# A change to a kernel

A Trainium2 kernel in raw Bass. Each change is traced through the code before it is run; then its result is given, and at the end why.

## The inputs

From the reference program:

~~~python
kernel_name = 'mk_xattn_seq_d1_seqx_r4_71cd49'
_drawn_inputs = setup_inputs
def setup_inputs(seed: int=0):
    np.random.seed(seed)
    _w = jnp.asarray
    def _rec_inputs():
        import jax
        import jax.numpy as jnp
        _rk = jax.random.key(seed)
        x = -0.000125 + 0.9999 * jax.random.normal(jax.random.fold_in(_rk, 1), (16, 112, 512), jnp.float32)
        _lenS = 112 - jax.random.randint(jax.random.fold_in(_rk, 7), (16,), 0, max(1, 112 // 4) + 1, jnp.int32)
        _lenS2 = 375 - jax.random.randint(jax.random.fold_in(_rk, 8), (16,), 0, max(1, 375 // 4) + 1, jnp.int32)
        _ctx_1024P = jax.random.normal(jax.random.fold_in(_rk, 11), (16, 16, 256), jnp.float32)
        _ctx_1024c = jax.random.dirichlet(jax.random.fold_in(_rk, 511), 0.3 * jnp.ones((16,), jnp.float32), (16, 375))
        _ctx_1024t = jnp.einsum('bsk,bkd->bsd', _ctx_1024c, _ctx_1024P)
        _ctx_1024t = _ctx_1024t * jax.lax.rsqrt(jnp.mean(jnp.square(_ctx_1024t)) + 1e-12) * 0.953939
        ctx_1024 = 4.13588e-05 + 0.999923 * (_ctx_1024t + 0.3 * jax.random.normal(jax.random.fold_in(_rk, 611), (16, 375, 256), jnp.float32))
        return (x, ctx_1024)
    x, ctx_1024 = _rec_inputs()
    def _L0_xattn_setup():
        import jax, jax.numpy as jnp
        import numpy as np
        EPS = 1e-06
        def _rmsnorm(x, w):
            var = jnp.mean(jnp.square(x), axis=-1, keepdims=True)
            return x * jax.lax.rsqrt(var + EPS) * w
        key = jax.random.key(seed)
        ks = jax.random.split(key, 6)
        B, N, M = (4, 1024, 512)
        d_model, memory_dim = (512, 256)
        hidden_states = jax.random.normal(ks[0], (B, N, d_model), dtype=jnp.float32)
        memory = jax.random.normal(ks[1], (B, M, memory_dim), dtype=jnp.float32)
        W_mem = jax.random.normal(ks[2], (d_model, memory_dim), dtype=jnp.float32) / np.sqrt(memory_dim)
        W_gate = jax.random.normal(ks[3], (d_model, 2 * d_model), dtype=jnp.float32) / np.sqrt(2 * d_model)
        b_gate = jax.random.normal(ks[4], (d_model,), dtype=jnp.float32) * 0.01
        norm_w = jnp.ones((d_model,), dtype=jnp.float32)
        return {'hidden_states': hidden_states, 'memory': memory, 'W_mem': W_mem, 'W_gate': W_gate, 'b_gate': b_gate, 'norm_w': norm_w}
    _L0_xattn_all = _L0_xattn_setup()
    _L0_xattn_in = {k: v for k, v in _L0_xattn_all.items() if k in ('W_mem', 'W_gate', 'b_gate', 'norm_w')}
    del _L0_xattn_all
    return {'x': x, 'ctx_1024': ctx_1024, 'L0_xattn_W_mem': _L0_xattn_in['W_mem'], 'L0_xattn_W_gate': _L0_xattn_in['W_gate'], 'L0_xattn_b_gate': _L0_xattn_in['b_gate'], 'L0_xattn_norm_w': _L0_xattn_in['norm_w']}
def setup_inputs(seed=0):
    import zlib
    import numpy as np
    out = dict(_drawn_inputs(seed))
    spreads = {'L0_xattn_norm_w': (1.0, 0.2)}
    factors = {'L0_xattn_b_gate': 50.776}
    for name, (base, spread) in spreads.items():
        noise = np.random.default_rng([zlib.crc32(name.encode()), seed]).standard_normal(out[name].shape)
        drawn = base * np.exp(spread * noise) if base else spread * noise
        out[name] = jnp.asarray(drawn.astype(out[name].dtype))
    for name, factor in factors.items():
        out[name] = (out[name] * factor).astype(out[name].dtype)
    return out
~~~

## The kernel

This version passes the check below.

~~~python
from contextlib import ExitStack
import concourse.bass as bass
from concourse import mybir
ALU = mybir.AluOpType
ACT = mybir.ActivationFunctionType
AX = mybir.AxisListType
F32 = mybir.dt.float32
F32R = mybir.dt.float32r
P = 128
B, N, M, D, E = 16, 112, 375, 512, 256
GROUP = 4
G = B // GROUP
NG = GROUP * N
KD, KE = D // P, E // P
MT = -(-M // P)
MROWS = [min(P, M - P * t) for t in range(MT)]
SCORE_SCALE = float(D) ** -0.5
EPS = 1e-6
def build(nc: bass.Bass, xT, memT, memN, w_mem, w_memT, w_gateT, vecs, outT):
    with ExitStack() as ctx:
        def sb(name, shape, dt=F32):
            return ctx.enter_context(nc.sbuf_tensor(name, shape, dt))
        def bank(name):
            return ctx.enter_context(nc.psum_tensor(name, [P, 512], F32))
        def sem(name):
            return ctx.enter_context(nc.semaphore(name))
        x = sb("x", [P, G, KD, NG])
        x_hi = sb("x_hi", [P, G, KD, NG], F32R)
        x_lo = sb("x_lo", [P, G, KD, NG], F32R)
        wq = sb("wq", [P, KD, E])
        wq_hi = sb("wq_hi", [P, KD, E], F32R)
        wq_lo = sb("wq_lo", [P, KD, E], F32R)
        wc = sb("wc", [P, KE, D])
        wc_hi = sb("wc_hi", [P, KE, D], F32R)
        wc_lo = sb("wc_lo", [P, KE, D], F32R)
        wg = sb("wg", [P, 2 * KD, D])
        wg_hi = sb("wg_hi", [P, KD, D], F32R)
        wg_lo = sb("wg_lo", [P, KD, D], F32R)
        ww_hi = sb("ww_hi", [P, KE, D], F32R)
        ww_lo = sb("ww_lo", [P, KE, D], F32R)
        bw = sb("bw", [P, 2 * KD])
        half_b = sb("half_b", [P, KD])
        ident = sb("ident", [N, N])
        mean_of = sb("mean_of", [P, P])
        mem_t = sb("mem_t", [P, GROUP, KE * M])
        mem_n = sb("mem_n", [P, GROUP, MT * E])
        qT = sb("qT", [P, KE, NG])
        neg_max = sb("neg_max", [P, 2])
        row_sum = sb("row_sum", [P, 2])
        row_inv = sb("row_inv", [P, 2])
        probs = sb("probs", [P, 2, M])
        probsT = sb("probsT", [P, 2, MT * N])
        aT_hi = sb("aT_hi", [P, 2, KE, NG], F32R)
        aT_lo = sb("aT_lo", [P, 2, KE, NG], F32R)
        gated = sb("gated", [P, 2, NG])
        squares = sb("squares", [P, 2, NG])
        sq_sum = sb("sq_sum", [P, NG])
        rstd = sb("rstd", [P, NG])
        eps = sb("eps", [P, 1])
        p_scores = bank("p_scores")
        p_probsT = bank("p_probsT")
        p_aT = bank("p_aT")
        p_q = bank("p_q")
        p_logit = [bank("p_logit0"), bank("p_logit1")]
        p_ctx = [bank("p_ctx0"), bank("p_ctx1")]
        ld_x = [sem(f"ld_x{g}") for g in range(G)]
        ld_wq, ld_wc, ld_wg1, ld_wg2, ld_bw = (sem(n) for n in ("ld_wq", "ld_wc", "ld_wg1", "ld_wg2", "ld_bw"))
        ld_memT = [sem(f"ld_memT{j}") for j in range(GROUP)]
        ld_memN = [sem(f"ld_memN{j}") for j in range(GROUP)]
        stored = sem("stored")
        zeroed, consts, bias_halved = sem("zeroed"), sem("consts"), sem("bias_halved")
        x0_hi, x0_lo, xs_hi, xs_lo = sem("x0_hi"), sem("x0_lo"), sem("xs_hi"), sem("xs_lo")
        wq_hi_ok, wq_lo_ok = sem("wq_hi_ok"), sem("wq_lo_ok")
        wc_hi_ok, wc_lo_ok = sem("wc_hi_ok"), sem("wc_lo_ok")
        wg_hi_ok, wg_lo_ok = sem("wg_hi_ok"), sem("wg_lo_ok")
        ww_made, ww_hi_ok, ww_lo_ok = sem("ww_made"), sem("ww_hi_ok"), sem("ww_lo_ok")
        q_made, q_ready = sem("q_made"), sem("q_ready")
        scores_made, max_made, exp_made, inv_made, probs_ready = (
            sem(n) for n in ("scores_made", "max_made", "exp_made", "inv_made", "probs_ready"))
        probsT_made, probsT_ready = sem("probsT_made"), sem("probsT_ready")
        aT_made, aT_hi_ready, aT_lo_ready = sem("aT_made"), sem("aT_hi_ready"), sem("aT_lo_ready")
        logit_made, ctx_made, tanh_made, gated_made, fused_made, sq_made = (
            sem(n) for n in ("logit_made", "ctx_made", "tanh_made", "gated_made", "fused_made", "sq_made"))
        sq_added = sem("sq_added")
        sq_sum_made, mean_made, rms_made, rstd_made, out_made = (
            sem(n) for n in ("sq_sum_made", "mean_made", "rms_made", "rstd_made", "out_made"))
        def f32(ap):
            return ap.bitcast(F32)
        block = ctx.enter_context(nc.Block())
        @block.sync
        def _(sp):
            def load_memory(b, j):
                sp.dma_start(mem_t[:, j, :], memT[b]).then_inc(ld_memT[j], 16)
                sp.dma_start(mem_n[:, j, :], memN[b]).then_inc(ld_memN[j], 16)
            sp.dma_start(wq[:, :, :], w_mem).then_inc(ld_wq, 16)
            sp.dma_start(x[:, 0], xT[0]).then_inc(ld_x[0], 16)
            load_memory(0, 0)
            sp.dma_start(wg[:, KD:], w_gateT[:, KD:]).then_inc(ld_wg2, 16)
            load_memory(1, 1)
            sp.dma_start(x[:, 1], xT[1]).then_inc(ld_x[1], 16)
            load_memory(2, 2)
            sp.dma_start(wg[:, 0:KD], w_gateT[:, 0:KD]).then_inc(ld_wg1, 16)
            load_memory(3, 3)
            sp.dma_start(wc[:, :, :], w_memT).then_inc(ld_wc, 16)
            sp.dma_start(bw[:, :], vecs).then_inc(ld_bw, 16)
            for g in range(2, G):
                sp.dma_start(x[:, g], xT[g]).then_inc(ld_x[g], 16)
            with sp.Fori(1, G) as g:
                for j in range(GROUP):
                    sp.wait_ge(aT_made, GROUP * g + (j - GROUP + 1))
                    load_memory(GROUP * g + j, j)
            with sp.Fori(0, G) as g:
                for c in range(KD):
                    sp.wait_ge(out_made, KD * g + c + 1)
                    sp.dma_start(outT[g, :, c], x[:, g, c]).then_inc(stored, 16)
            sp.wait_ge(stored, 16 * G * KD)
        @block.tensor
        def _(pe):
            def three(out, w_hi, w_lo, m_hi, m_lo, first, last):
                pe.matmul(out, w_hi, m_hi, start=first, stop=False)
                pe.matmul(out, w_lo, m_hi, start=False, stop=False)
                return pe.matmul(out, w_hi, m_lo, start=False, stop=last)
            def project_q(g):
                for e in range(KE):
                    if e:
                        pe.wait_ge(q_ready, KE * g + e)
                    for k in range(KD):
                        if e == 0:
                            split_x(g, k)
                        mm = three(p_q[:, 0:NG], wq_hi[:, k, e * P:(e + 1) * P], wq_lo[:, k, e * P:(e + 1) * P],
                                   x_hi[:, g, k], x_lo[:, g, k], k == 0, k == KD - 1)
                    mm.then_inc(q_made, 1)
            def split_x(g, k):
                if isinstance(g, int) and g == 0:
                    pe.wait_ge(x0_hi, k + 1)
                    pe.wait_ge(x0_lo, k + 1)
                elif k == 0:
                    pe.wait_ge(xs_lo, g)
            def score(b, j):
                pe.wait_ge(ld_memT[j], 16 * (b // GROUP + 1) if isinstance(b, int) else b * 4 + (16 - 4 * j))
                for e in range(KE):
                    mm = pe.matmul(p_scores[0:N, 0:M], qT[:, e, j * N:(j + 1) * N],
                                   mem_t[:, j, e * M:(e + 1) * M], start=(e == 0), stop=(e == KE - 1))
                mm.then_inc(scores_made, 1)
            def transpose_probs(b, j):
                pe.wait_ge(probs_ready, b + 1)
                for t in range(MT):
                    mm = pe.transpose(p_probsT[0:MROWS[t], t * N:(t + 1) * N],
                                      probs[0:N, j % 2, t * P:t * P + MROWS[t]], ident[:, :])
                mm.then_inc(probsT_made, 1)
            def attend(b, j):
                pe.wait_ge(probsT_ready, b + 1)
                pe.wait_ge(ld_memN[j], 16 * (b // GROUP + 1) if isinstance(b, int) else b * 4 + (16 - 4 * j))
                for e in range(KE):
                    for t in range(MT):
                        mm = pe.matmul(p_aT[:, e * N:(e + 1) * N],
                                       mem_n[0:MROWS[t], j, t * E + e * P:t * E + (e + 1) * P],
                                       probsT[0:MROWS[t], j % 2, t * N:(t + 1) * N],
                                       start=(t == 0), stop=(t == MT - 1))
                mm.then_inc(aT_made, 1)
            def logits_from_x(g, c, ks=range(KD)):
                for k in ks:
                    mm = three(p_logit[c % 2][:, 0:NG], wg_hi[:, k, c * P:(c + 1) * P],
                               wg_lo[:, k, c * P:(c + 1) * P], x_hi[:, g, k], x_lo[:, g, k], k == 0, False)
                return mm
            def logits_from_a(g, c, par):
                for e in range(KE):
                    mm = three(p_logit[c % 2][:, 0:NG], ww_hi[:, e, c * P:(c + 1) * P],
                               ww_lo[:, e, c * P:(c + 1) * P], aT_hi[:, par, e], aT_lo[:, par, e],
                               False, e == KE - 1)
                mm.then_inc(logit_made, 1)
            def context(g, c, par):
                for e in range(KE):
                    mm = three(p_ctx[c % 2][:, 0:NG], wc_hi[:, e, c * P:(c + 1) * P],
                               wc_lo[:, e, c * P:(c + 1) * P], aT_hi[:, par, e], aT_lo[:, par, e],
                               e == 0, e == KE - 1)
                mm.then_inc(ctx_made, 1)
            def mean_square(g):
                pe.wait_ge(sq_sum_made, g + 1)
                pe.matmul(p_logit[1][:, 0:NG], mean_of[:, :], sq_sum[:, :], start=True, stop=True).then_inc(mean_made, 1)
            pe.wait_ge(wq_hi_ok, 1)
            pe.wait_ge(wq_lo_ok, 1)
            project_q(0)
            for j in range(GROUP):
                if j == 0:
                    pe.wait_ge(q_ready, KE)
                else:
                    pe.wait_ge(exp_made, j)
                score(j, j)
                if j == 0:
                    pe.wait_ge(ld_wg2, 16)
                    for e in range(KE):
                        for k in range(KD):
                            mm = pe.matmul(p_ctx[e][:, 0:D], wq[:, k, e * P:(e + 1) * P], wg[:, KD + k],
                                           start=(k == 0), stop=(k == KD - 1))
                        mm.then_inc(ww_made, 1)
                    pe.wait_ge(consts, 2)
                transpose_probs(j, j)
                if j == GROUP - 1:
                    pe.wait_ge(wg_lo_ok, KD)
                    logits_from_x(0, 0)
                if j:
                    pe.wait_ge(aT_lo_ready, j)
                attend(j, j)
            pe.wait_ge(wc_lo_ok, KE)
            pe.wait_ge(ww_lo_ok, KE)
            with pe.Fori(1, G) as g:
                par = (g + 1) % 2
                for j in range(GROUP):
                    b = GROUP * g + j
                    if j == 0:
                        project_q(g)
                        pe.wait_ge(aT_lo_ready, GROUP * g)
                        logits_from_a(g - 1, j, par)
                        pe.wait_ge(q_ready, KE * g + KE)
                        score(b, j)
                        context(g - 1, j, par)
                        logits_from_x(g - 1, 1, range(0, KD // 2))
                        transpose_probs(b, j)
                        logits_from_x(g - 1, 1, range(KD // 2, KD))
                    else:
                        pe.wait_ge(exp_made, b)
                        score(b, j)
                        logits_from_a(g - 1, j, par)
                        if j >= 2:
                            pe.wait_ge(gated_made, KD * g + (j - 1 - KD))
                        context(g - 1, j, par)
                        transpose_probs(b, j)
                        pe.wait_ge(tanh_made, KD * g + (j - KD))
                        if j < GROUP - 1:
                            logits_from_x(g - 1, j + 1)
                        else:
                            logits_from_x(g, 0)
                    pe.wait_ge(aT_lo_ready, b)
                    attend(b, j)
                mean_square(g - 1)
            pe.wait_ge(aT_lo_ready, B)
            par = (G - 1) % 2
            for c in range(KD):
                logits_from_a(G - 1, c, par)
                if c >= 2:
                    pe.wait_ge(gated_made, KD * (G - 1) + c - 1)
                context(G - 1, c, par)
                if c < KD - 1:
                    if c == 0:
                        pe.wait_ge(rms_made, G - 1)
                    else:
                        pe.wait_ge(tanh_made, KD * (G - 1) + c)
                    logits_from_x(G - 1, c + 1)
            mean_square(G - 1)
        @block.scalar
        def _(act):
            def exponentials(b, j):
                act.wait_ge(max_made, b + 1)
                nc.scalar.activation(probs[0:N, j % 2], p_scores[0:N, 0:M], ACT.Exp, bias=neg_max[0:N, j % 2:j % 2 + 1],
                                     accum_out=row_sum[0:N, j % 2:j % 2 + 1]).then_inc(exp_made, 1)
            def read_q(g):
                for e in range(KE):
                    act.wait_ge(q_made, KE * g + e + 1)
                    nc.scalar.activation(qT[:, e], p_q[:, 0:NG], ACT.Copy, scale=SCORE_SCALE).then_inc(q_ready, 1)
            def high_a(b, j, par):
                act.wait_ge(aT_made, b + 1)
                nc.scalar.activation(aT_hi[:, par, :, j * N:(j + 1) * N],
                                     p_aT[:, 0:KE * N].rearrange("p (e n) -> p e n", e=KE),
                                     ACT.Copy).then_inc(aT_hi_ready, 1)
            def tanh(g, c):
                act.wait_ge(logit_made, KD * g + c + 1)
                nc.scalar.activation(gated[:, c % 2], p_logit[c % 2][:, 0:NG], ACT.Tanh, bias=half_b[:, c:c + 1],
                                     scale=0.5).then_inc(tanh_made, 1)
            def square(g, c):
                act.wait_ge(fused_made, KD * g + c + 1)
                nc.scalar.activation(squares[:, c % 2], x[:, g, c], ACT.Square).then_inc(sq_made, 1)
            def root(g):
                act.wait_ge(mean_made, g + 1)
                nc.scalar.activation(rstd[:, :], p_logit[1][:, 0:NG], ACT.Sqrt, bias=eps[:, 0:1]).then_inc(rms_made, 1)
            act.wait_ge(ld_wq, 16)
            nc.scalar.activation(wq_hi[:, :, :], wq[:, :, :], ACT.Copy).then_inc(wq_hi_ok, 1)
            act.wait_ge(ld_x[0], 16)
            for k in range(KD):
                nc.scalar.activation(x_hi[:, 0, k], x[:, 0, k], ACT.Copy).then_inc(x0_hi, 1)
            read_q(0)
            exponentials(0, 0)
            for e in range(KE):
                act.wait_ge(ww_made, e + 1)
                nc.scalar.activation(ww_hi[:, e], p_ctx[e][:, 0:D], ACT.Copy).then_inc(ww_hi_ok, 1)
            high_a(0, 0, 0)
            for j in range(1, GROUP):
                exponentials(j, j)
                if j == 1:
                    act.wait_ge(ld_wg1, 16)
                    for k in range(KD):
                        nc.scalar.activation(wg_hi[:, k], wg[:, k], ACT.Copy).then_inc(wg_hi_ok, 1)
                if j == 2:
                    act.wait_ge(ld_wc, 16)
                    for e in range(KE):
                        nc.scalar.activation(wc_hi[:, e], wc[:, e], ACT.Copy, scale=0.5).then_inc(wc_hi_ok, 1)
                high_a(j, j, 0)
            act.wait_ge(bias_halved, 2)
            with act.Fori(1, G) as g:
                for j in range(GROUP):
                    b = GROUP * g + j
                    if j == 0:
                        read_q(g)
                        tanh(g - 1, j)
                        exponentials(b, j)
                    else:
                        exponentials(b, j)
                        tanh(g - 1, j)
                    high_a(b, j, g % 2)
                    square(g - 1, j)
                root(g - 1)
            for c in range(KD):
                tanh(G - 1, c)
                square(G - 1, c)
            root(G - 1)
        @block.vector
        def _(dve):
            def low(out, whole, high, ready, done):
                if ready is not None:
                    dve.wait_ge(*ready)
                nc.vector.tensor_tensor(out, whole, f32(high), ALU.subtract).then_inc(done, 1)
            def neg_row_max(b, j):
                dve.wait_ge(scores_made, b + 1)
                nc.vector.tensor_reduce(neg_max[0:N, j % 2:j % 2 + 1], p_scores[0:N, 0:M], AX.X, ALU.max,
                                        negate=True).then_inc(max_made, 1)
            def normalise(b, j):
                dve.wait_ge(exp_made, b + 1)
                nc.vector.reciprocal(row_inv[0:N, j % 2:j % 2 + 1], row_sum[0:N, j % 2:j % 2 + 1]).then_inc(inv_made, 1)
                dve.wait_ge(inv_made, b + 1)
                nc.vector.tensor_scalar(probs[0:N, j % 2], probs[0:N, j % 2], row_inv[0:N, j % 2:j % 2 + 1], None,
                                        ALU.mult).then_inc(probs_ready, 1)
            def read_probsT(b, j):
                dve.wait_ge(probsT_made, b + 1)
                full = (MT - 1) * N
                nc.vector.tensor_copy(probsT[:, j % 2, 0:full], p_probsT[:, 0:full])
                nc.vector.tensor_copy(probsT[0:MROWS[-1], j % 2, full:], p_probsT[0:MROWS[-1], full:MT * N])\
                    .then_inc(probsT_ready, 1)
            def low_a(b, j, par):
                dve.wait_ge(aT_hi_ready, b + 1)
                low(aT_lo[:, par, :, j * N:(j + 1) * N], p_aT[:, 0:KE * N].rearrange("p (e n) -> p e n", e=KE),
                    aT_hi[:, par, :, j * N:(j + 1) * N], None, aT_lo_ready)
            def gate_context(g, c):
                dve.wait_ge(tanh_made, KD * g + c + 1)
                dve.wait_ge(ctx_made, KD * g + c + 1)
                nc.vector.scalar_tensor_tensor(out=gated[:, c % 2], in0=gated[:, c % 2], scalar=1.0,
                                               in1=p_ctx[c % 2][:, 0:NG], op0=ALU.add, op1=ALU.mult)\
                    .then_inc(gated_made, 1)
            def outputs(g):
                dve.wait_ge(rms_made, g + 1)
                nc.vector.reciprocal(rstd[:, :], rstd[:, :]).then_inc(rstd_made, 1)
                dve.wait_ge(rstd_made, g + 1)
                for c in range(KD):
                    nc.vector.scalar_tensor_tensor(out=x[:, g, c], in0=x[:, g, c], scalar=bw[:, KD + c:KD + c + 1],
                                                   in1=rstd[:, :], op0=ALU.mult, op1=ALU.mult).then_inc(out_made, 1)
            dve.wait_ge(wq_hi_ok, 1)
            low(wq_lo[:, :, :], wq[:, :, :], wq_hi[:, :, :], None, wq_lo_ok)
            for k in range(KD):
                low(x_lo[:, 0, k], x[:, 0, k], x_hi[:, 0, k], (x0_hi, k + 1), x0_lo)
            neg_row_max(0, 0)
            normalise(0, 0)
            read_probsT(0, 0)
            for e in range(KE):
                low(ww_lo[:, e], p_ctx[e][:, 0:D], ww_hi[:, e], (ww_hi_ok, e + 1), ww_lo_ok)
            low_a(0, 0, 0)
            for j in range(1, GROUP):
                neg_row_max(j, j)
                normalise(j, j)
                if j == 2:
                    for k in range(KD):
                        low(wg_lo[:, k], wg[:, k], wg_hi[:, k], (wg_hi_ok, k + 1), wg_lo_ok)
                read_probsT(j, j)
                low_a(j, j, 0)
            for e in range(KE):
                dve.wait_ge(wc_hi_ok, e + 1)
                nc.vector.scalar_tensor_tensor(out=wc_lo[:, e], in0=wc[:, e], scalar=0.5, in1=f32(wc_hi[:, e]),
                                               op0=ALU.mult, op1=ALU.subtract).then_inc(wc_lo_ok, 1)
            dve.wait_ge(ld_bw, 16)
            nc.vector.tensor_scalar(half_b[:, :], bw[:, 0:KD], 0.5, None, ALU.mult).then_inc(bias_halved, 1)
            nc.vector.memset(eps[:, :], EPS).then_inc(bias_halved, 1)
            with dve.Fori(1, G) as g:
                for j in range(GROUP):
                    b = GROUP * g + j
                    neg_row_max(b, j)
                    normalise(b, j)
                    gate_context(g - 1, j)
                    read_probsT(b, j)
                    low_a(b, j, g % 2)
                outputs(g - 1)
            for c in range(KD):
                gate_context(G - 1, c)
            outputs(G - 1)
        @block.gpsimd
        def _(pool):
            nc.gpsimd.memset(ident[:, :], 0.0).then_inc(zeroed, 1)
            pool.wait_ge(zeroed, 1)
            nc.gpsimd.affine_select(out=ident[:, :], in_=ident[:, :], compare_op=ALU.not_equal, fill=1.0, base=0,
                                    pattern=[[-1, N]], channel_multiplier=1).then_inc(consts, 1)
            nc.gpsimd.memset(mean_of[:, :], 1.0 / D).then_inc(consts, 1)
            for g in range(1, G):
                pool.wait_ge(ld_x[g], 16)
                nc.gpsimd.tensor_copy(x_hi[:, g], x[:, g]).then_inc(xs_hi, 1)
                pool.wait_ge(xs_hi, g)
                nc.gpsimd.tensor_tensor(x_lo[:, g], x[:, g], f32(x_hi[:, g]), ALU.subtract).then_inc(xs_lo, 1)
            def fuse(g, c):
                pool.wait_ge(gated_made, KD * g + c + 1)
                nc.gpsimd.tensor_tensor(x[:, g, c], x[:, g, c], gated[:, c % 2], ALU.add).then_inc(fused_made, 1)
                pool.wait_ge(sq_made, KD * g + c + 1)
                if c == 1:
                    nc.gpsimd.tensor_tensor(sq_sum[:, :], squares[:, 0], squares[:, 1], ALU.add).then_inc(sq_added, 1)
                if c > 1:
                    pool.wait_ge(sq_added, (KD - 2) * g + c - 1)
                    nc.gpsimd.tensor_tensor(sq_sum[:, :], sq_sum[:, :], squares[:, c % 2], ALU.add)\
                        .then_inc(sq_added if c < KD - 1 else sq_sum_made, 1)
            pool.wait_ge(x0_lo, KD)
            with pool.Fori(0, G) as g:
                for c in range(KD):
                    fuse(g, c)
_INS = ["x", "ctx_1024", "L0_xattn_W_mem", "L0_xattn_W_gate", "L0_xattn_b_gate", "L0_xattn_norm_w"]
def kernel(**inputs):
    import numpy as np
    import concourse.bacc as bacc
    from concourse.bass_utils import run_bass_kernel_spmd as run
    x, mem, w_mem, w_gate, b_gate, norm_w = (np.asarray(inputs[n]) for n in _INS)
    def lay(a):
        return np.ascontiguousarray(a)
    padded = np.zeros((B, MT * P, E), mem.dtype)
    padded[:, :M] = mem
    arrays = {
        "xT": lay(x.reshape(G, NG, KD, P).transpose(0, 3, 2, 1)),
        "memT": lay(mem.reshape(B, M, KE, P).transpose(0, 3, 2, 1)).reshape(B, P, KE * M),
        "memN": lay(padded.reshape(B, MT, P, E).transpose(0, 2, 1, 3)).reshape(B, P, MT * E),
        "w_mem": lay(w_mem.reshape(KD, P, E).transpose(1, 0, 2)),
        "w_memT": lay(w_mem.reshape(D, KE, P).transpose(2, 1, 0)),
        "w_gateT": lay(w_gate.reshape(D, 2 * KD, P).transpose(2, 1, 0)),
        "vecs": lay(np.concatenate([b_gate.reshape(KD, P), norm_w.reshape(KD, P)]).transpose()),
    }
    nc = bacc.Bacc("TRN2", target_bir_lowering=False, num_devices=1)
    args = [nc.dram_tensor(n, a.shape, mybir.dt.from_np(a.dtype), kind="ExternalInput").ap() for n, a in arrays.items()]
    out = nc.dram_tensor("outT", (G, P, KD, NG), F32, kind="ExternalOutput").ap()
    build(nc, *args, out)
    r = run(nc, [arrays], core_ids=[0])
    return r.results[0]["outT"].transpose(0, 3, 2, 1).reshape(B, N, D)
~~~

## The check

Each version is built for the chip and then run in the instruction-level simulator with its race detector on. The run must end, and the outputs must be finite and agree with the reference within bounds. A version can fail by a data race, a semaphore race, a deadlock, NaN or inf, wrong values, a read of memory that it has not written, or a refusal by the build. The simulator fills memory that was never written with NaN and refuses most reads of bytes that still belong to an earlier tile.

## Change 1, to the kernel above

~~~diff
--- before.py
+++ after.py
@@ -45,26 +45,32 @@
         mem_t = sb("mem_t", [P, GROUP, KE * M])
         mem_n = sb("mem_n", [P, GROUP, MT * E])
         qT = sb("qT", [P, KE, NG])
-        neg_max = sb("neg_max", [P, 2])
-        row_sum = sb("row_sum", [P, 2])
-        row_inv = sb("row_inv", [P, 2])
-        probs = sb("probs", [P, 2, M])
+        neg_max = sb("neg_max", [P, GROUP])
+        row_sum = sb("row_sum", [P, GROUP])
+        row_inv = sb("row_inv", [P, GROUP])
+        probs = sb("probs", [P, GROUP, M])
         probsT = sb("probsT", [P, 2, MT * N])
         aT_hi = sb("aT_hi", [P, 2, KE, NG], F32R)
         aT_lo = sb("aT_lo", [P, 2, KE, NG], F32R)
-        gated = sb("gated", [P, 2, NG])
-        squares = sb("squares", [P, 2, NG])
+        spent = wg[:, KD:].rearrange("p k d -> p (k d)")
+        gated = spent[:, 0:2 * NG].rearrange("p (s n) -> p s n", s=2)
+        squares = spent[:, 2 * NG:4 * NG].rearrange("p (s n) -> p s n", s=2)
         sq_sum = sb("sq_sum", [P, NG])
         rstd = sb("rstd", [P, NG])
         eps = sb("eps", [P, 1])
         p_scores = bank("p_scores")
         p_probsT = bank("p_probsT")
         p_aT = bank("p_aT")
-        p_q = bank("p_q")
+        p_q0 = bank("p_q0")
         p_logit = [bank("p_logit0"), bank("p_logit1")]
         p_ctx = [bank("p_ctx0"), bank("p_ctx1")]
-        ld_x = [sem(f"ld_x{g}") for g in range(G)]
-        ld_wq, ld_wc, ld_wg1, ld_wg2, ld_bw = (sem(n) for n in ("ld_wq", "ld_wc", "ld_wg1", "ld_wg2", "ld_bw"))
+        p_q = [p_q0, p_aT]
+        p_scores_first = [p_scores, p_ctx[0], p_ctx[1], p_logit[1]]
+        p_ww = [p_logit[0], p_q0]
+        ld_x = [sem(f"ld_x_{g}") for g in range(G)]
+        ld_x0 = [sem(f"ld_x0_{k}") for k in range(KD)]
+        ld_wq = [sem(f"ld_wq_{k}") for k in range(KD)]
+        ld_wc, ld_wg1, ld_wg2, ld_bw = (sem(n) for n in ("ld_wc", "ld_wg1", "ld_wg2", "ld_bw"))
         ld_memT = [sem(f"ld_memT{j}") for j in range(GROUP)]
         ld_memN = [sem(f"ld_memN{j}") for j in range(GROUP)]
         stored = sem("stored")
@@ -82,33 +88,36 @@
         logit_made, ctx_made, tanh_made, gated_made, fused_made, sq_made = (
             sem(n) for n in ("logit_made", "ctx_made", "tanh_made", "gated_made", "fused_made", "sq_made"))
         sq_added = sem("sq_added")
-        sq_sum_made, mean_made, rms_made, rstd_made, out_made = (
-            sem(n) for n in ("sq_sum_made", "mean_made", "rms_made", "rstd_made", "out_made"))
+        sq_sum_made, mean_made, log_made, rstd_made, out_made = (
+            sem(n) for n in ("sq_sum_made", "mean_made", "log_made", "rstd_made", "out_made"))
         def f32(ap):
             return ap.bitcast(F32)
         block = ctx.enter_context(nc.Block())
         @block.sync
         def _(sp):
-            def load_memory(b, j):
+            def load_memT(b, j):
                 sp.dma_start(mem_t[:, j, :], memT[b]).then_inc(ld_memT[j], 16)
+            def load_memN(b, j):
                 sp.dma_start(mem_n[:, j, :], memN[b]).then_inc(ld_memN[j], 16)
-            sp.dma_start(wq[:, :, :], w_mem).then_inc(ld_wq, 16)
-            sp.dma_start(x[:, 0], xT[0]).then_inc(ld_x[0], 16)
-            load_memory(0, 0)
+            for k in range(KD):
+                sp.dma_start(wq[:, k], w_mem[:, k]).then_inc(ld_wq[k], 16)
+                sp.dma_start(x[:, 0, k], xT[0, :, k]).then_inc(ld_x0[k], 16)
+            load_memT(0, 0)
             sp.dma_start(wg[:, KD:], w_gateT[:, KD:]).then_inc(ld_wg2, 16)
-            load_memory(1, 1)
-            sp.dma_start(x[:, 1], xT[1]).then_inc(ld_x[1], 16)
-            load_memory(2, 2)
+            for j in range(1, GROUP):
+                load_memT(j, j)
             sp.dma_start(wg[:, 0:KD], w_gateT[:, 0:KD]).then_inc(ld_wg1, 16)
-            load_memory(3, 3)
+            for j in range(GROUP):
+                load_memN(j, j)
             sp.dma_start(wc[:, :, :], w_memT).then_inc(ld_wc, 16)
             sp.dma_start(bw[:, :], vecs).then_inc(ld_bw, 16)
-            for g in range(2, G):
+            for g in range(1, G):
                 sp.dma_start(x[:, g], xT[g]).then_inc(ld_x[g], 16)
             with sp.Fori(1, G) as g:
                 for j in range(GROUP):
                     sp.wait_ge(aT_made, GROUP * g + (j - GROUP + 1))
-                    load_memory(GROUP * g + j, j)
+                    load_memT(GROUP * g + j, j)
+                    load_memN(GROUP * g + j, j)
             with sp.Fori(0, G) as g:
                 for c in range(KD):
                     sp.wait_ge(out_made, KD * g + c + 1)
@@ -120,33 +129,25 @@
                 pe.matmul(out, w_hi, m_hi, start=first, stop=False)
                 pe.matmul(out, w_lo, m_hi, start=False, stop=False)
                 return pe.matmul(out, w_hi, m_lo, start=False, stop=last)
-            def project_q(g):
-                for e in range(KE):
-                    if e:
-                        pe.wait_ge(q_ready, KE * g + e)
-                    for k in range(KD):
-                        if e == 0:
-                            split_x(g, k)
-                        mm = three(p_q[:, 0:NG], wq_hi[:, k, e * P:(e + 1) * P], wq_lo[:, k, e * P:(e + 1) * P],
-                                   x_hi[:, g, k], x_lo[:, g, k], k == 0, k == KD - 1)
-                    mm.then_inc(q_made, 1)
-            def split_x(g, k):
-                if isinstance(g, int) and g == 0:
-                    pe.wait_ge(x0_hi, k + 1)
-                    pe.wait_ge(x0_lo, k + 1)
-                elif k == 0:
-                    pe.wait_ge(xs_lo, g)
-            def score(b, j):
+            def q_part(g, e, k):
+                return three(p_q[e][:, 0:NG], wq_hi[:, k, e * P:(e + 1) * P], wq_lo[:, k, e * P:(e + 1) * P],
+                             x_hi[:, g, k], x_lo[:, g, k], k == 0, k == KD - 1)
+            def product_of_weights(e):
+                for k in range(KD):
+                    mm = pe.matmul(p_ww[e][:, 0:D], wq[:, k, e * P:(e + 1) * P], wg[:, KD + k],
+                                   start=(k == 0), stop=(k == KD - 1))
+                mm.then_inc(ww_made, 1)
+            def score(b, j, into=p_scores):
                 pe.wait_ge(ld_memT[j], 16 * (b // GROUP + 1) if isinstance(b, int) else b * 4 + (16 - 4 * j))
                 for e in range(KE):
-                    mm = pe.matmul(p_scores[0:N, 0:M], qT[:, e, j * N:(j + 1) * N],
+                    mm = pe.matmul(into[0:N, 0:M], qT[:, e, j * N:(j + 1) * N],
                                    mem_t[:, j, e * M:(e + 1) * M], start=(e == 0), stop=(e == KE - 1))
                 mm.then_inc(scores_made, 1)
             def transpose_probs(b, j):
                 pe.wait_ge(probs_ready, b + 1)
                 for t in range(MT):
                     mm = pe.transpose(p_probsT[0:MROWS[t], t * N:(t + 1) * N],
-                                      probs[0:N, j % 2, t * P:t * P + MROWS[t]], ident[:, :])
+                                      probs[0:N, j, t * P:t * P + MROWS[t]], ident[:, :])
                 mm.then_inc(probsT_made, 1)
             def attend(b, j):
                 pe.wait_ge(probsT_ready, b + 1)
@@ -178,27 +179,25 @@
             def mean_square(g):
                 pe.wait_ge(sq_sum_made, g + 1)
                 pe.matmul(p_logit[1][:, 0:NG], mean_of[:, :], sq_sum[:, :], start=True, stop=True).then_inc(mean_made, 1)
-            pe.wait_ge(wq_hi_ok, 1)
-            pe.wait_ge(wq_lo_ok, 1)
-            project_q(0)
-            for j in range(GROUP):
-                if j == 0:
-                    pe.wait_ge(q_ready, KE)
-                else:
-                    pe.wait_ge(exp_made, j)
-                score(j, j)
-                if j == 0:
-                    pe.wait_ge(ld_wg2, 16)
-                    for e in range(KE):
-                        for k in range(KD):
-                            mm = pe.matmul(p_ctx[e][:, 0:D], wq[:, k, e * P:(e + 1) * P], wg[:, KD + k],
-                                           start=(k == 0), stop=(k == KD - 1))
-                        mm.then_inc(ww_made, 1)
-                    pe.wait_ge(consts, 2)
+            for k in range(KD):
+                pe.wait_ge(wq_lo_ok, k + 1)
+                pe.wait_ge(x0_lo, k + 1)
+                for e in range(KE):
+                    mm = q_part(0, e, k)
+                    if k == KD - 1:
+                        mm.then_inc(q_made, 1)
+            pe.wait_ge(ld_wg2, 16)
+            product_of_weights(0)
+            pe.wait_ge(q_ready, KE)
+            for j in range(GROUP):
+                score(j, j, p_scores_first[j])
+            product_of_weights(1)
+            pe.wait_ge(consts, 2)
+            pe.wait_ge(ww_lo_ok, 1)
+            for j in range(GROUP):
                 transpose_probs(j, j)
-                if j == GROUP - 1:
-                    pe.wait_ge(wg_lo_ok, KD)
-                    logits_from_x(0, 0)
+                pe.wait_ge(wg_lo_ok, j + 1)
+                logits_from_x(0, 0, [j])
                 if j:
                     pe.wait_ge(aT_lo_ready, j)
                 attend(j, j)
@@ -206,19 +205,24 @@
             pe.wait_ge(ww_lo_ok, KE)
             with pe.Fori(1, G) as g:
                 par = (g + 1) % 2
+                pe.wait_ge(xs_lo, g)
+                for e in range(KE):
+                    if e:
+                        pe.wait_ge(aT_lo_ready, GROUP * g)
+                    for k in range(KD):
+                        mm = q_part(g, e, k)
+                    mm.then_inc(q_made, 1)
                 for j in range(GROUP):
                     b = GROUP * g + j
                     if j == 0:
-                        project_q(g)
-                        pe.wait_ge(aT_lo_ready, GROUP * g)
-                        logits_from_a(g - 1, j, par)
+                        logits_from_a(g - 1, 0, par)
                         pe.wait_ge(q_ready, KE * g + KE)
                         score(b, j)
-                        context(g - 1, j, par)
+                        context(g - 1, 0, par)
                         logits_from_x(g - 1, 1, range(0, KD // 2))
                         transpose_probs(b, j)
                         logits_from_x(g - 1, 1, range(KD // 2, KD))
-                    else:
+                    elif j < GROUP - 1:
                         pe.wait_ge(exp_made, b)
                         score(b, j)
                         logits_from_a(g - 1, j, par)
@@ -227,13 +231,19 @@
                         context(g - 1, j, par)
                         transpose_probs(b, j)
                         pe.wait_ge(tanh_made, KD * g + (j - KD))
-                        if j < GROUP - 1:
-                            logits_from_x(g - 1, j + 1)
-                        else:
-                            logits_from_x(g, 0)
+                        logits_from_x(g - 1, j + 1)
+                    else:
+                        logits_from_a(g - 1, j, par)
+                        pe.wait_ge(gated_made, KD * g + (j - 1 - KD))
+                        context(g - 1, j, par)
+                        pe.wait_ge(exp_made, b)
+                        score(b, j)
+                        pe.wait_ge(tanh_made, KD * g + (j - KD))
+                        logits_from_x(g, 0)
+                        transpose_probs(b, j)
+                        mean_square(g - 1)
                     pe.wait_ge(aT_lo_ready, b)
                     attend(b, j)
-                mean_square(g - 1)
             pe.wait_ge(aT_lo_ready, B)
             par = (G - 1) % 2
             for c in range(KD):
@@ -243,21 +253,21 @@
                 context(G - 1, c, par)
                 if c < KD - 1:
                     if c == 0:
-                        pe.wait_ge(rms_made, G - 1)
+                        pe.wait_ge(log_made, G - 1)
                     else:
                         pe.wait_ge(tanh_made, KD * (G - 1) + c)
                     logits_from_x(G - 1, c + 1)
             mean_square(G - 1)
         @block.scalar
         def _(act):
-            def exponentials(b, j):
+            def exponentials(b, j, scores=p_scores):
                 act.wait_ge(max_made, b + 1)
-                nc.scalar.activation(probs[0:N, j % 2], p_scores[0:N, 0:M], ACT.Exp, bias=neg_max[0:N, j % 2:j % 2 + 1],
-                                     accum_out=row_sum[0:N, j % 2:j % 2 + 1]).then_inc(exp_made, 1)
+                nc.scalar.activation(probs[0:N, j], scores[0:N, 0:M], ACT.Exp, bias=neg_max[0:N, j:j + 1],
+                                     accum_out=row_sum[0:N, j:j + 1]).then_inc(exp_made, 1)
             def read_q(g):
                 for e in range(KE):
                     act.wait_ge(q_made, KE * g + e + 1)
-                    nc.scalar.activation(qT[:, e], p_q[:, 0:NG], ACT.Copy, scale=SCORE_SCALE).then_inc(q_ready, 1)
+                    nc.scalar.activation(qT[:, e], p_q[e][:, 0:NG], ACT.Copy, scale=SCORE_SCALE).then_inc(q_ready, 1)
             def high_a(b, j, par):
                 act.wait_ge(aT_made, b + 1)
                 nc.scalar.activation(aT_hi[:, par, :, j * N:(j + 1) * N],
@@ -272,43 +282,52 @@
                 nc.scalar.activation(squares[:, c % 2], x[:, g, c], ACT.Square).then_inc(sq_made, 1)
             def root(g):
                 act.wait_ge(mean_made, g + 1)
-                nc.scalar.activation(rstd[:, :], p_logit[1][:, 0:NG], ACT.Sqrt, bias=eps[:, 0:1]).then_inc(rms_made, 1)
-            act.wait_ge(ld_wq, 16)
-            nc.scalar.activation(wq_hi[:, :, :], wq[:, :, :], ACT.Copy).then_inc(wq_hi_ok, 1)
-            act.wait_ge(ld_x[0], 16)
-            for k in range(KD):
+                nc.scalar.activation(rstd[:, :], p_logit[1][:, 0:NG], ACT.Ln, bias=eps[:, 0:1]).then_inc(log_made, 1)
+                act.wait_ge(log_made, g + 1)
+                nc.scalar.activation(rstd[:, :], rstd[:, :], ACT.Exp, scale=-0.5).then_inc(rstd_made, 1)
+            for k in range(KD):
+                act.wait_ge(ld_wq[k], 16)
+                nc.scalar.activation(wq_hi[:, k], wq[:, k], ACT.Copy).then_inc(wq_hi_ok, 1)
+                act.wait_ge(ld_x0[k], 16)
                 nc.scalar.activation(x_hi[:, 0, k], x[:, 0, k], ACT.Copy).then_inc(x0_hi, 1)
             read_q(0)
-            exponentials(0, 0)
-            for e in range(KE):
+            def high_ww(e):
                 act.wait_ge(ww_made, e + 1)
-                nc.scalar.activation(ww_hi[:, e], p_ctx[e][:, 0:D], ACT.Copy).then_inc(ww_hi_ok, 1)
-            high_a(0, 0, 0)
-            for j in range(1, GROUP):
-                exponentials(j, j)
+                nc.scalar.activation(ww_hi[:, e], p_ww[e][:, 0:D], ACT.Copy).then_inc(ww_hi_ok, 1)
+            high_ww(0)
+            for j in range(GROUP):
+                exponentials(j, j, p_scores_first[j])
+            act.wait_ge(ld_wg1, 16)
+            for k in range(KD):
+                nc.scalar.activation(wg_hi[:, k], wg[:, k], ACT.Copy).then_inc(wg_hi_ok, 1)
+            high_ww(1)
+            for j in range(GROUP):
+                high_a(j, j, 0)
                 if j == 1:
-                    act.wait_ge(ld_wg1, 16)
-                    for k in range(KD):
-                        nc.scalar.activation(wg_hi[:, k], wg[:, k], ACT.Copy).then_inc(wg_hi_ok, 1)
-                if j == 2:
                     act.wait_ge(ld_wc, 16)
                     for e in range(KE):
                         nc.scalar.activation(wc_hi[:, e], wc[:, e], ACT.Copy, scale=0.5).then_inc(wc_hi_ok, 1)
-                high_a(j, j, 0)
+            for g in range(1, G):
+                act.wait_ge(ld_x[g], 16)
+                nc.scalar.activation(x_hi[:, g], x[:, g], ACT.Copy).then_inc(xs_hi, 1)
             act.wait_ge(bias_halved, 2)
             with act.Fori(1, G) as g:
+                read_q(g)
                 for j in range(GROUP):
                     b = GROUP * g + j
-                    if j == 0:
-                        read_q(g)
+                    if 0 < j < GROUP - 1:
+                        exponentials(b, j)
+                        tanh(g - 1, j)
+                    else:
                         tanh(g - 1, j)
                         exponentials(b, j)
+                    if j < GROUP - 1:
+                        high_a(b, j, g % 2)
+                        square(g - 1, j)
                     else:
-                        exponentials(b, j)
-                        tanh(g - 1, j)
-                    high_a(b, j, g % 2)
-                    square(g - 1, j)
-                root(g - 1)
+                        square(g - 1, j)
+                        root(g - 1)
+                        high_a(b, j, g % 2)
             for c in range(KD):
                 tanh(G - 1, c)
                 square(G - 1, c)
@@ -319,15 +338,15 @@
                 if ready is not None:
                     dve.wait_ge(*ready)
                 nc.vector.tensor_tensor(out, whole, f32(high), ALU.subtract).then_inc(done, 1)
-            def neg_row_max(b, j):
+            def neg_row_max(b, j, scores=p_scores):
                 dve.wait_ge(scores_made, b + 1)
-                nc.vector.tensor_reduce(neg_max[0:N, j % 2:j % 2 + 1], p_scores[0:N, 0:M], AX.X, ALU.max,
+                nc.vector.tensor_reduce(neg_max[0:N, j:j + 1], scores[0:N, 0:M], AX.X, ALU.max,
                                         negate=True).then_inc(max_made, 1)
             def normalise(b, j):
                 dve.wait_ge(exp_made, b + 1)
-                nc.vector.reciprocal(row_inv[0:N, j % 2:j % 2 + 1], row_sum[0:N, j % 2:j % 2 + 1]).then_inc(inv_made, 1)
+                nc.vector.reciprocal(row_inv[0:N, j:j + 1], row_sum[0:N, j:j + 1]).then_inc(inv_made, 1)
                 dve.wait_ge(inv_made, b + 1)
-                nc.vector.tensor_scalar(probs[0:N, j % 2], probs[0:N, j % 2], row_inv[0:N, j % 2:j % 2 + 1], None,
+                nc.vector.tensor_scalar(probs[0:N, j], probs[0:N, j], row_inv[0:N, j:j + 1], None,
                                         ALU.mult).then_inc(probs_ready, 1)
             def read_probsT(b, j):
                 dve.wait_ge(probsT_made, b + 1)
@@ -345,31 +364,31 @@
                 nc.vector.scalar_tensor_tensor(out=gated[:, c % 2], in0=gated[:, c % 2], scalar=1.0,
                                                in1=p_ctx[c % 2][:, 0:NG], op0=ALU.add, op1=ALU.mult)\
                     .then_inc(gated_made, 1)
+                dve.wait_ge(gated_made, KD * g + c + 1)
+                nc.vector.tensor_tensor(x[:, g, c], x[:, g, c], gated[:, c % 2], ALU.add).then_inc(fused_made, 1)
             def outputs(g):
-                dve.wait_ge(rms_made, g + 1)
-                nc.vector.reciprocal(rstd[:, :], rstd[:, :]).then_inc(rstd_made, 1)
                 dve.wait_ge(rstd_made, g + 1)
                 for c in range(KD):
                     nc.vector.scalar_tensor_tensor(out=x[:, g, c], in0=x[:, g, c], scalar=bw[:, KD + c:KD + c + 1],
                                                    in1=rstd[:, :], op0=ALU.mult, op1=ALU.mult).then_inc(out_made, 1)
-            dve.wait_ge(wq_hi_ok, 1)
-            low(wq_lo[:, :, :], wq[:, :, :], wq_hi[:, :, :], None, wq_lo_ok)
-            for k in range(KD):
+            for k in range(KD):
+                low(wq_lo[:, k], wq[:, k], wq_hi[:, k], (wq_hi_ok, k + 1), wq_lo_ok)
                 low(x_lo[:, 0, k], x[:, 0, k], x_hi[:, 0, k], (x0_hi, k + 1), x0_lo)
-            neg_row_max(0, 0)
-            normalise(0, 0)
-            read_probsT(0, 0)
-            for e in range(KE):
-                low(ww_lo[:, e], p_ctx[e][:, 0:D], ww_hi[:, e], (ww_hi_ok, e + 1), ww_lo_ok)
-            low_a(0, 0, 0)
-            for j in range(1, GROUP):
-                neg_row_max(j, j)
+            def low_ww(e):
+                low(ww_lo[:, e], p_ww[e][:, 0:D], ww_hi[:, e], (ww_hi_ok, e + 1), ww_lo_ok)
+            low_ww(0)
+            neg_row_max(0, 0, p_scores_first[0])
+            for j in range(GROUP):
+                if j < GROUP - 1:
+                    neg_row_max(j + 1, j + 1, p_scores_first[j + 1])
                 normalise(j, j)
-                if j == 2:
-                    for k in range(KD):
-                        low(wg_lo[:, k], wg[:, k], wg_hi[:, k], (wg_hi_ok, k + 1), wg_lo_ok)
+            for k in range(KD):
+                low(wg_lo[:, k], wg[:, k], wg_hi[:, k], (wg_hi_ok, k + 1), wg_lo_ok)
+            for j in range(GROUP):
                 read_probsT(j, j)
                 low_a(j, j, 0)
+                if j == 0:
+                    low_ww(1)
             for e in range(KE):
                 dve.wait_ge(wc_hi_ok, e + 1)
                 nc.vector.scalar_tensor_tensor(out=wc_lo[:, e], in0=wc[:, e], scalar=0.5, in1=f32(wc_hi[:, e]),
@@ -380,9 +399,14 @@
             with dve.Fori(1, G) as g:
                 for j in range(GROUP):
                     b = GROUP * g + j
-                    neg_row_max(b, j)
-                    normalise(b, j)
-                    gate_context(g - 1, j)
+                    if j < GROUP - 1:
+                        neg_row_max(b, j)
+                        normalise(b, j)
+                        gate_context(g - 1, j)
+                    else:
+                        gate_context(g - 1, j)
+                        neg_row_max(b, j)
+                        normalise(b, j)
                     read_probsT(b, j)
                     low_a(b, j, g % 2)
                 outputs(g - 1)
@@ -397,24 +421,19 @@
                                     pattern=[[-1, N]], channel_multiplier=1).then_inc(consts, 1)
             nc.gpsimd.memset(mean_of[:, :], 1.0 / D).then_inc(consts, 1)
             for g in range(1, G):
-                pool.wait_ge(ld_x[g], 16)
-                nc.gpsimd.tensor_copy(x_hi[:, g], x[:, g]).then_inc(xs_hi, 1)
                 pool.wait_ge(xs_hi, g)
                 nc.gpsimd.tensor_tensor(x_lo[:, g], x[:, g], f32(x_hi[:, g]), ALU.subtract).then_inc(xs_lo, 1)
-            def fuse(g, c):
-                pool.wait_ge(gated_made, KD * g + c + 1)
-                nc.gpsimd.tensor_tensor(x[:, g, c], x[:, g, c], gated[:, c % 2], ALU.add).then_inc(fused_made, 1)
+            def add_squares(g, c):
                 pool.wait_ge(sq_made, KD * g + c + 1)
                 if c == 1:
                     nc.gpsimd.tensor_tensor(sq_sum[:, :], squares[:, 0], squares[:, 1], ALU.add).then_inc(sq_added, 1)
-                if c > 1:
+                else:
                     pool.wait_ge(sq_added, (KD - 2) * g + c - 1)
                     nc.gpsimd.tensor_tensor(sq_sum[:, :], sq_sum[:, :], squares[:, c % 2], ALU.add)\
                         .then_inc(sq_added if c < KD - 1 else sq_sum_made, 1)
-            pool.wait_ge(x0_lo, KD)
             with pool.Fori(0, G) as g:
-                for c in range(KD):
-                    fuse(g, c)
+                for c in range(1, KD):
+                    add_squares(g, c)
 _INS = ["x", "ctx_1024", "L0_xattn_W_mem", "L0_xattn_W_gate", "L0_xattn_b_gate", "L0_xattn_norm_w"]
 def kernel(**inputs):
     import numpy as np
~~~

### Trace

1. The hunks, in order.
 - Buffers: `neg_max`, `row_sum`, `row_inv`, `probs` go from 2 to `GROUP` slots. `gated` and `squares` become views of `wg[:, KD:]`.
 - Banks: `p_q = [p_q0, p_aT]`, `p_scores_first = [p_scores, p_ctx[0], p_ctx[1], p_logit[1]]`, `p_ww = [p_logit[0], p_q0]`.
 - Semaphores: per-chunk `ld_wq[k]` and `ld_x0[k]`; `rms_made` becomes `log_made`.
 - sync: split and reordered loads.
 - tensor: `q_part`, `product_of_weights`, four scores at once, `logits_from_x(0, 0, [j])`, a reordered j=3, `mean_square` before the last `attend`.
 - scalar: `x_hi[g]` for g≥1 moves here; `root` becomes Ln, then Exp with scale -0.5, incrementing `rstd_made`.
 - vector: the add into `x` (`fused_made`) moves here from gpsimd; the reciprocal of `rstd` goes.
 - gpsimd: `fuse` becomes `add_squares` for c=1..3, with no wait on `gated_made` and no write of `x`.

2. Space and the alias. `wg[:, KD:]` holds 4*512 = 2048 floats per partition; the views use 4*448 = 1792, so they fit. `probs` grows by 3000 bytes while the two old buffers free 7168, so the total falls. Last reader of the gate weights there: `product_of_weights(1)`, which then raises `ww_made` to 2. The first `tanh` writes `gated` after `high_ww(1)` on scalar waited for `ww_made` 2. Closed.

3. Prologue banks. Both q groups are open at once, but in `p_q0` and `p_aT`, so neither start flag clears the other's bits. `product_of_weights(0)` uses `p_logit[0]`. After `q_ready` 2, scores go to four separate banks and `product_of_weights(1)` to `p_q0`, already read by `read_q(0)`. `logits_from_x(0, 0, [0])` starts in `p_logit[0]` after `ww_lo_ok` 1, and `low_ww(0)` itself followed `ww_hi_ok` 1. `attend(0, 0)` writes `p_aT`, released by `q_ready` 2. Later writes to the ctx banks and `p_logit[1]` follow `probs_ready` 4, which implies `exp_made` 4. Closed.

4. Can the prologue deadlock? Vector: max 0, max 1, normalise 0, max 2, normalise 1, max 3, normalise 2, normalise 3, then `wg_lo`. Scalar: exponentials 0 to 3, `wg_hi`, `high_ww(1)`, `high_a(0)`. Tensor makes all four scores without waiting for an exponential. It then waits `wg_lo_ok` 1, reached after normalise 3. `attend(0)` gives `aT_made` 1, scalar gives `aT_hi_ready` 1, vector gives `aT_lo_ready` 1 and then does `low_ww(1)`, whose `ww_hi_ok` 2 came earlier. No cycle.

5. Loop, g=1. `q_part(1, 0)` writes `p_q0` after `ww_lo_ok` 2. `q_part(1, 1)` writes `p_aT` after `aT_lo_ready` 4. `attend(4, 0)` overwrites `p_aT` only after `q_ready` 4. `score(5)` waits `exp_made` 5, so `p_scores` is free. At g=2, `score(8)` follows `transpose_probs(7)`, which waited `probs_ready` 8. `qT` is rewritten after `q_made`, raised behind the previous scores; the Trainium skill's TensorE page says matmuls complete in program order. Closed.

6. The moved j=3, b=7. Tensor: `logits_from_a(0, 3)`, wait `gated_made` 2, `context(0, 3)`, wait `exp_made` 7, `score(7)`, wait `tanh_made` 3, `logits_from_x(1, 0)`, wait `probs_ready` 8, `mean_square(0)`, `attend(7)`. Scalar: tanh 3, exponential 7, square 3, root, `high_a(7)`. Vector: gate 3, max 7, normalise 7. Square 3 needs `fused_made` 4, from gate 3, which needs tanh 3 and context 3; neither depends on later work. `mean_square` to root to `high_a` is a chain. No deadlock. `mean_square` writes `p_logit[1]` after tanh 3 read it, through `sq_sum_made` 1. In the next trip, `logits_from_x(1, 1)` comes after `aT_lo_ready` 8, hence after root. In the tail, `log_made` 3 guards it.

7. The four softmax slots. `neg_max` slot j is rewritten at b+4, after vector's own `normalise(b)` waited `exp_made` b+1. `row_sum` is rewritten after `max_made` b+5, which vector raises behind its reciprocal of b. `probs` slot j is rewritten behind `scores_made` b+5, and tensor had transposed b before that. Closed.

8. `gated` slots. Tanh c=2 overwrites `gated[:, 0]`, read by vector's add for c=0. Scalar ran `square(g, 0)` earlier, and that waited `fused_made` KD*g+1. Closed. `x[:, g, c]`: the add on vector is a write after gpsimd's read for `x_lo[:, g]`; `ctx_made` and `logit_made` follow tensor's wait on `xs_lo`. Closed.

9. `squares` slots. Who releases `squares[:, 0]` before the write for c=2? Writer: `act.wait_ge(fused_made, KD * g + c + 1)`, then Square into `squares[:, c % 2]`. Reader: gpsimd, after `sq_made` KD*g+2, runs `tensor_tensor(sq_sum, squares[:, 0], squares[:, 1])`. Before the change `fused_made` was incremented by gpsimd in `fuse(g, 2)`, issued behind the c=1 sum, so the wait carried that release. Now vector's `gate_context` increments `fused_made`.

10. Search for another path at g=0. `square(0, 2)` needs `fused_made` 3. That comes from vector's add for c=2, behind `gated_made` 3, `tanh_made` 3 and `ctx_made` 3. `gated_made` is vector's own, and the other two come from scalar and from tensor. What do these engines take from gpsimd by then? `consts` and `xs_lo` predate every sum. `sq_added` is waited on only by gpsimd. `sq_sum_made` is waited on only in `mean_square(0)`, and rises after square 3. So nothing orders the sum reading `squares[:, 0]` at c=1 before Square c=2 writes it. Likewise `squares[:, 1]` is read by the c=1 sum and written by Square c=3 with no edge between.

11. Does another trip close it? c=2 into the next g's c=0 is closed: `square(g, 0)` follows `root(g-1)`, through `mean_made` and `sq_sum_made`. c=1 to c=2 within a group is open for g=0, 1, 2 in the loop and g=3 in the tail, where `square(G - 1, c)` calls follow closely.

12. Rest. `sq_sum` is rewritten at c=1 after `sq_made` KD*g+2, behind the previous root, hence behind `mean_square`. `rstd`: Ln is waited on through `log_made` before Exp; the next Ln follows vector's `outputs(g-1)` through `fused_made`. `outputs` reads `x` after `rstd_made`, downstream of square and of the add. Loads of `mem_t` and `mem_n` still follow `aT_made`. All closed.

13. Weighing. The only fault found is the lost release of `squares`: gpsimd's read at c=1 against scalar's writes at c=2 and c=3. The missing edge is there on every schedule. In time, the sum may usually finish before the overwrite, so values could come out right, and the one doubt is whether the detector judges by ordering or by overlap. The forecast is a data race on the `squares` view, first in group 0 inside the g=1 trip.

Verdict before the run: it fails with a data race (chance of passing: 8 in 100).

### Result

The version failed with a data race.

~~~text
RaceCondition: Single-core race (core 0)
WRITE(wg) without proper synchronization with prior op READ(wg) which is Pool instruction #12, but this WRITE is only synchronized with Pool instructions through #9.
Prior Instruction I-1239 :  PL TensorTensor wait:S[sq_made]>=R[Pool_tmp_1236] out=[dt.float32@sq_sum_set:[[448, 128], [1, 448]]] in=[dt.float32@wg_set+2944:[[4096, 128], [1, 448]], dt.float32@wg_set+3392:[[4096, 128], [1, 448]]] op=AluOpType.add  update:S[sq_added]++1
Current Instruction I-902 : ACT Activation out=[dt.float32@wg_set+2944:[[4096, 128], [1, 448]]] in=[dt.float32@x_set:R[Activation_tmp_900][[7168, 128], [1, 448]], 0, 1, 0] func=ActivationFunctionType.Square  update:S[sq_made]++1
~~~

## Trying a fix

Steps 9 and 10 name this fault. I-1239 is Pool's c=1 sum, reading `squares` slots 0 and 1 at offsets 2944 and 3392; I-902 is scalar's Square into offset 2944, slot 0. Pool instruction #12 is that read, while scalar is ordered only through #9. The missing edge is on `sq_added`.

~~~diff
--- before.py
+++ after.py
@@ -280,4 +280,6 @@
             def square(g, c):
                 act.wait_ge(fused_made, KD * g + c + 1)
+                if c == 2:
+                    act.wait_ge(sq_added, (KD - 2) * g + 1)
                 nc.scalar.activation(squares[:, c % 2], x[:, g, c], ACT.Square).then_inc(sq_made, 1)
             def root(g):
~~~

`sq_added` reaches 2*g + 1 when the c=1 sum of group g completes. The wait releases slot 0 for c=2 and, by scalar order, slot 1 for c=3. That sum needs only squares 0 and 1, so no cycle arises. The next increment, from the c=2 sum, follows Pool's own wait on the same count, so the count is not racy. What remains is a second fault in the large change; the recounted banks and slots show none. Chance of passing: 90 in 100.

The patched version passed the check.

The pass confirms that one wait on `sq_added` closes the reported pair and that no second fault in the change stops the check; the patched version was not run on a chip. It cures the fault with no more order than needed. It gives up the overlap of the c=1 sum with Square c=2 and with what Scalar issues behind that Square, since the wait stands in Scalar's stream. Vector's `gate_context` could wait instead before its c=2 add into `x`, which would hold back that add too.

## Why change 1 failed

A wait releases a buffer only if the counted increment is ordered behind the buffer's last reader. Before the change, Pool's `fuse(g, 2)` raised `fused_made` behind its c=1 sum, and that order protected `squares`. This comes from the message and the code. The Trainium skill's architecture overview says that engines run in parallel unless a semaphore joins them and calls unsynchronised access a real hazard. A chip could therefore sum overwritten squares; how often is not run.

The trace in hindsight. The forecast of a data race on `squares` was right; the message does not print the group, so the part that says group 0 comes first stays unconfirmed. Steps 9 and 10 decided it, and step 11 rightly closed c=0 of the next group. The result settles the doubt of step 13: the detector judges by ordering. The message shows the slot 0 pair. The slot 1 pair of c=3, also named in step 10, was not reported, but the wait added at c=2 covers it through Scalar's own order. The patched version therefore has neither open.

To carry over. When an instruction moves to another engine and takes its semaphore increment along, list every wait on that semaphore. Check which buffer releases it used to carry through the old engine's order, as `fused_made` did for `squares`.
